# A change to a kernel

A Trainium2 kernel in raw Bass. Each change is traced through the code before it is run; then its result is given, and at the end why.

## The inputs

From the reference program:

~~~python
kernel_name = 'mk_gnn_resnorm_d1_gnn_r8_62d724'
~~~

The reference program's inputs, by name, type and shape:

~~~text
x: float32 [8192, 256]
src: int32 [131072]
dst: int32 [131072]
edge_attr_64: float32 [131072, 64]
L0_gnn_w_e: float32 [64, 256]
L0_gnn_b_e: float32 [256]
L0_gnn_w1: float32 [256, 256]
L0_gnn_b1: float32 [256]
L0_gnn_w2: float32 [256, 256]
L0_gnn_b2: float32 [256]
L0_gnn_bn1_g: float32 [256]
L0_gnn_bn1_b: float32 [256]
L0_gnn_in_w: float32 [768, 256]
L0_gnn_in_b: float32 [768]
L0_gnn_out_w: float32 [256, 256]
L0_gnn_out_b: float32 [256]
L0_gnn_bn2_g: float32 [256]
L0_gnn_bn2_b: float32 [256]
L0_gnn_m_w1: float32 [256, 512]
L0_gnn_m_b1: float32 [512]
L0_gnn_m_w2: float32 [512, 256]
L0_gnn_m_b2: float32 [256]
L0_gnn_bn3_g: float32 [256]
L0_gnn_bn3_b: float32 [256]
~~~

## The kernel

This version passes the check below. Parts that the changes do not touch are left out, as marked.

~~~python
from contextlib import ExitStack
import concourse.bass as bass
from concourse import mybir
fp32 = mybir.dt.float32
f32r = mybir.dt.float32r
i32 = mybir.dt.int32
ALU = mybir.AluOpType
ACT = mybir.ActivationFunctionType
AX = mybir.AxisListType
N, C, E, ED = 8192, 256, 131072, 64
H, NPG = 4, 32
DH = C // H
CC = C // 128
P = 128
TG = 8
GE = TG * P
NG = E // GE
PG = TG // 2
NP = NG * PG
IT = 32
GI = NG // IT
TI = GI * PG // 2
ND = NP // 2
NB = N // IT
NX = 8
NM = 8
NEA = 2
AHEAD = 3
XB = 32
XB_ROWS = N // XB // P
XB_PAIR = 2 * XB + 16
SLACK = 2
BN_SCALE = 1.0 / (1.0 + 1e-5) ** 0.5
LN_EPS = 1e-5
PER = N // NG
V_INB, V_B1, V_B2, V_G1, V_A1, V_OB, V_G2, V_A2, V_MB1, V_MB2, V_G3, V_A3 = (
    0, 6, 8, 10, 12, 14, 16, 18, 20, 24, 26, 28)
NV = 30
NODE_TURNS = 13
LAST_START = ND + 6
NODE_START = [TI * (j + 2) + 1 for j in range(IT - 1)] + [LAST_START]
TURNS = LAST_START + NODE_TURNS
def nodes_in(turn):
    return [(j, turn - at) for j, at in enumerate(NODE_START) if 0 <= turn - at < NODE_TURNS]
def heads_in(turn):
    return [(i, turn - TI * i - 1) for i in range(IT) if 1 <= turn - TI * i <= 2 * TI]
class Kept:
    pass
def gnn_layer(nc, t, out):
    k = Kept()
    k.t, k.out = t, out
    k.sum_dram = nc.dram_tensor("sum_dram", (N, C), fp32, kind="Internal").ap()
    k.oT_dram = nc.dram_tensor("oT_dram", (IT, P, CC, NB), fp32, kind="Internal").ap()
    k.xb_dram = nc.dram_tensor("xb_dram", (N, C), fp32, kind="Internal").ap()
    with ExitStack() as ctx:
        def sb(name, shape, dt=fp32):
            return ctx.enter_context(nc.sbuf_tensor(name, shape, dt))
        k.bank = [ctx.enter_context(nc.psum_tensor(f"bank{n}", [P, 512], fp32)) for n in range(6)]
        k.EA, k.G = k.bank[0:4], k.bank[4]
        k.both = ctx.enter_context(nc.psum_tensor("both", [P, 1024], fp32))
        k.X = [k.both[:, 0:512], k.bank[5], k.both[:, 512:1024]]
        k.aggT = sb("aggT", [P, CC, N])
        k.ident, k.iota = sb("ident", [P, P]), sb("iota", [P, P])
        k.even, k.eps = sb("even", [P, 1]), sb("eps", [P, 1])
        k.vecT = sb("vecT", [P, NV])
        k.s12 = sb("s12", [P, 8])
        k.c0, k.c3, k.mb1 = sb("c0", [P, CC]), sb("c3", [P, CC]), sb("mb1", [P, 4])
        k.fold = sb("fold", [P, CC])
        k.base_i, k.bad_i = sb("base_i", [P, P], i32), sb("bad_i", [P, 1], i32)
        k.lohi = sb("lohi", [P, 6])
        k.srcs = sb("srcs", [P, NG * TG], i32)
        k.rel = sb("rel", [P, NG, TG])
        k.weh, k.wel = sb("weh", [P, C], f32r), sb("wel", [P, C], f32r)
        k.be_rows, k.be_hl = sb("be_rows", [P, C]), sb("be_hl", [P, C], f32r)
        k.be_ones = sb("be_ones", [P, P], f32r)
        k.xrow = sb("xrow", [P, 2, XB_ROWS, C])
        k.iwT, k.owT = sb("iwT", [P, CC, 3 * C]), sb("owT", [P, CC, C])
        k.w1, k.w2 = sb("w1", [P, CC, C]), sb("w2", [P, CC, C])
        k.m1, k.m2 = sb("m1", [P, CC, 2 * C]), sb("m2", [P, 4, C])
        k.xg = sb("xg", [P, NX, 2 * C])
        k.ea, k.eahl = sb("ea", [P, NEA, 4 * P]), sb("eahl", [P, 2, 2, 4 * P], f32r)
        k.mh, k.ml = sb("mh", [P, NM, 2 * C], f32r), sb("ml", [P, NM, 2 * C], f32r)
        k.onehot = sb("onehot", [P, 2, TG, P], f32r)
        k.agg = sb("agg", [P, C])
        k.xT = sb("xT", [P, 3, CC, NB])
        k.qT, k.kT = sb("qT", [P, CC, NB]), sb("kT", [P, CC, NB])
        k.vn = sb("vn", [P, 2, C])
        k.dif, k.probT = sb("dif", [P, 2 * H, NPG]), sb("probT", [P, 2 * H, P])
        k.ex = k.prob = k.dif
        k.mx, k.sm, k.rs = sb("mx", [P, 2 * H]), sb("sm", [P, 2 * H]), sb("rs", [P, 2 * H])
        k.oT = sb("oT", [P, 2, CC, NB])
        k.h1, k.o, k.z = sb("h1", [P, CC, NB]), sb("o", [P, CC, NB]), sb("z", [P, CC, NB])
        k.h2 = sb("h2", [P, 4, NB])
        k.xn, k.y = sb("xn", [P, 1, 2, C]), sb("y", [P, 1, 2, C])
        k.dst_g = k.h2[:, :, :].rearrange("p c n -> p (c n)").bitcast(i32)
        k.dst_p = k.oT[:, :, :, :].rearrange("p a c (g t) -> p (a c g) t", t=TG).bitcast(i32)
        k.we = k.qT[:, 0, :]
        k.gammas = k.aggT[:, 0, N - 3 * C:N].rearrange("p (a c) -> p a c", c=C)
        k.r = k.y[:, 0, :, :]
        k.stats, k.mv = sb("stats", [P, 2, 6]), sb("mv", [P, 2, 2])
        k.logv, k.root = sb("logv", [P, 2]), sb("root", [P, 2])
        k.rstd, k.fix = sb("rstd", [P, 2]), sb("fix", [P, 2])
        program(nc, k)
def program(nc, k):
    t, EA, G, X = k.t, k.EA, k.G, k.X
    aggT, ident, vecT, s12 = k.aggT, k.ident, k.vecT, k.s12
    xg, ea, eahl, mh, ml, onehot = k.xg, k.ea, k.eahl, k.mh, k.ml, k.onehot
    with ExitStack() as ctx:
        def sem(name):
            return ctx.enter_context(nc.semaphore(name))
        s_src, s_src2, s_dstg, s_dstp = (sem(f"s_{n}_loaded") for n in (
            "src", "src_rest", "dst_groups", "dst_tiles"))
        s_we, s_vec, s_in, s_ow, s_w1, s_w2, s_m1, s_m2, s_gam = (
            sem(f"s_{n}_loaded") for n in ("we", "vectors", "in_w", "out_w", "w1", "w2",
                                           "m1", "m2", "gammas"))
        s_ber = sem("s_be_rows_loaded")
        s_xrow = [sem(f"s_x_part_{n}") for n in range(2)]
        s_xadd, s_xbst = sem("s_be_added"), [sem(f"s_xb_stored_{n}") for n in range(2)]
        s_ident, s_set, s_own = sem("s_ident"), sem("s_banks_set"), sem("s_setup_chain")
        s_base, s_baseT = sem("s_base_made"), sem("s_base_spread")
        s_scaled, s_fold, s_c0, s_mc = (sem(n) for n in ("s_weights_scaled", "s_v_bias_folded",
                                                         "s_c0_made", "s_m1_c0"))
        s_bias = sem("s_biases_made")
        s_ea = [sem(f"s_edge_attr_{n}") for n in range(NEA)]
        s_xg = [sem(f"s_gathered_{n}") for n in range(NX)]
        s_be = sem("s_be_split")
        s_seed, s_prod, s_mh, s_ml = (sem(n) for n in ("s_x_seeded", "s_ea_product", "s_msg_high",
                                                       "s_msg_low"))
        s_seg, s_agg, s_aggT, s_added = (sem(n) for n in (
            "s_group_summed", "s_agg_copied", "s_agg_transposed", "s_agg_added"))
        s_oh = sem("s_onehot_made")
        s_weh, s_wel = sem("s_we_high"), sem("s_we_low")
        s_eab, s_eah, s_eal = (sem(n) for n in ("s_ea_high_in_bank", "s_ea_high", "s_ea_low"))
        s_pre = [sem(f"s_agg_preloaded_{n}") for n in range(2)]
        s_xT = [sem(f"s_xT_loaded_{n}") for n in range(3)]
        s_qc, s_v, s_vc = sem("s_q_k_copied"), sem("s_v"), sem("s_v_copied")
        s_sc, s_dif, s_exp, s_prob, s_soft = (sem(n) for n in (
            "s_scores", "s_scores_shifted", "s_exp", "s_probs", "s_softmax_chain"))
        s_av, s_oc = sem("s_attention_out"), sem("s_attention_out_copied")
        s_ost = [sem(f"s_oT_stored_{n}") for n in range(2)]
        s_p1, s_h1, s_p2, s_o, s_z = (sem(n) for n in ("s_w1_product", "s_h1", "s_w2_product",
                                                       "s_out_made", "s_z"))
        s_p3, s_h2, s_p4 = sem("s_m1_product"), sem("s_h2"), sem("s_m2_product")
        s_xn = [sem(f"s_x_rows_{n}") for n in range(2)]
        s_r, s_st, s_mv, s_log, s_root, s_rs, s_y = (sem(n) for n in (
            "s_row", "s_stats", "s_variance", "s_log_variance", "s_root", "s_rstd_chain", "s_y"))
        s_out = [sem(f"s_out_stored_{n}") for n in range(2)]
        s_go = sem("s_general_go")
        g = General(sem)
        block = ctx.enter_context(nc.Block())
# ... lines 151 to 153 left out
        def _(sp):
            def load_ea(n):
                if n >= NEA:
                    sp.wait_ge(s_eah, n - NEA + 1)
                    sp.wait_ge(s_eal, n - NEA + 1)
                sp.dma_start(ea[:, n % NEA, :], t["ea"][n, :, :]).then_inc(s_ea[n % NEA], 16)
            def load_xT(i):
                if i >= 3:
                    sp.wait_ge(s_o, i - 2)
                    sp.wait_ge(s_v, i - 2)
                sp.dma_start(k.xT[:, i % 3, :, :], t["xT"][i, :, :, :]).then_inc(s_xT[i % 3], 16)
            def preload(i):
                if i >= 2:
                    sp.wait_ge(s_pre[i % 2], 16 * (i // 2))
                sp.dma_start(aggT[:, :, i * NB:(i + 1) * NB],
                             t["xT"][i, :, :, :]).then_inc(s_pre[i % 2], 16)
# ... lines 170 to 180 left out
            def load_part(m):
                if m >= 2:
                    sp.wait_ge(s_xbst[m % 2], 16 * (m // 2))
                sp.dma_start(k.xrow[:, m % 2, :, :], x_parts[m, :, :, :]).then_inc(s_xrow[m % 2], 16)
            for m in range(2):
                load_part(m)
            for turn in range(TURNS):
                i, p = turn // TI, turn % TI
                if turn == 0:
                    load_ea(2)
                if turn % 2 == 0 and turn // 2 + 3 < NG:
                    load_ea(turn // 2 + 3)
                m = turn
# ... lines 194 to 197 left out
                if 2 <= m + 1 < XB:
                    load_part(m + 1)
                if p == 3 and i + AHEAD < IT:
                    preload(i + AHEAD)
                if p == 5 and i + 1 < IT:
                    load_xT(i + 1)
                for h, step in heads_in(turn):
# ... lines 205 to 220 left out
            def stored():
                for n in range(2):
                    sp.wait_ge(s_out[n], 16 * (IT // 2))
                    sp.wait_ge(s_ost[n], 16 * (IT // 2))
            with sp.If(sp.value_load(k.bad_i[0:1, 0:1], min_val=0, max_val=1) > 0):
                stored()
                sp.sem_inc(s_go, 1)
# ... lines 228 to 230 left out
        def _(pool):
# ... lines 232 to 240 left out
            for q in range(NP):
# ... lines 242 to 250 left out
                for n in range(2):
# ... lines 252 to 256 left out
                    ).then_inc(s_xg[q % NX], 16)
            with pool.If(pool.value_load(k.bad_i[0:1, 0:1], min_val=0, max_val=1) > 0):
                pool.wait_ge(s_go, 1)
                general_pool(nc, k, g, pool)
        @block.scalar
        def _(act):
            nc.scalar.preload_act_table_set("natural_log_exp_and_others")
            act.dma_start(k.be_rows[:, :], t["be_rows"]).then_inc(s_ber, 16)
            act.dma_start(k.we[:, :], t["we"]).then_inc(s_we, 16)
            act.dma_start(vecT[:, :], t["vec"]).then_inc(s_vec, 16)
            act.dma_start(k.iwT[:, :, :], t["in_w"]).then_inc(s_in, 16)
            act.dma_start(k.gammas[:, :, :], t["gammas"]).then_inc(s_gam, 16)
# ... lines 269 to 273 left out
            def seed(q):
                act.wait_ge(s_xg[q % NX], 32 * (q // NX + 1))
                if q < 4:
                    act.wait_ge(s_set, 1)
                else:
                    act.wait_ge(s_ml, q - 3)
                if q % 4 == 2 and 6 <= q and q // 4 + 2 <= NG:
                    act.wait_ge(s_eal, q // 4 + 2)
                nc.scalar.copy(EA[q % 4][:, :], xg[:, q % NX, :]).then_inc(s_seed, 1)
            def high(q):
                act.wait_ge(s_prod, q // 2 + 1)
                nc.scalar.activation(mh[:, q % NM, :], EA[q % 4][:, :], ACT.Relu
                                     ).then_inc(s_mh, 1)
            def round_ea(n, bank):
                act.wait_ge(s_ea[n % NEA], 16 * (n // NEA + 1))
                nc.scalar.copy(bank[:, :].bitcast(f32r), ea[:, n % NEA, :]).then_inc(s_eab, 1)
            def high_ea(n):
                nc.scalar.copy(eahl[0:ED, n % 2, 0, :], ea[0:ED, n % NEA, :])
                nc.scalar.copy(eahl[ED:P, n % 2, 1, :], ea[ED:P, n % NEA, :]).then_inc(s_eah, 1)
            def copy_agg(n):
                act.wait_ge(s_seg, n + 1)
                nc.scalar.copy(k.agg[:, :], G[:, 0:C]).then_inc(s_agg, 1)
            def biased(to, of, bias, func):
                for c in range(CC):
                    ins = nc.scalar.activation(to[:, c, :], of[:, c * NB:(c + 1) * NB], func,
                                               bias=bias[:, c:c + 1])
                return ins
            def attention(i, step):
                if step == 4:
                    if i == 0:
                        act.wait_ge(s_vec, 16)
                    biased(k.kT, X[0], vecT[:, V_INB + 2:V_INB + 4], ACT.Identity)
                    biased(k.qT, X[2], vecT[:, V_INB:V_INB + 2], ACT.Identity).then_inc(s_qc, 1)
                if step == 6:
                    act.wait_ge(s_dif, i + 1)
                    nc.scalar.activation(k.ex[:, :, :], k.dif[:, :, :], ACT.Exp,
                                         scale=DH ** -0.5).then_inc(s_exp, 1)
                if step == 9:
                    if i == IT - 1:
                        act.wait_ge(s_v, i + 1)
                    nc.scalar.copy(k.vn[:, :, :].rearrange("p b c -> p (b c)"), X[0][:, :]
                                   ).then_inc(s_vc, 1)
                if step == 11:
                    if i == IT - 1:
                        act.wait_ge(s_av, i + 1)
                    if i >= 2:
                        act.wait_ge(s_ost[i % 2], 16 * (i // 2))
                    nc.scalar.copy(k.oT[:, i % 2, :, :].rearrange("p c n -> p (c n)"), X[1][:, :]
                                   ).then_inc(s_oc, 1)
            def node(j, step):
                A, B, L, M, D = (X[1], X[1], X[1], X[2], X[2]) if j < IT - 1 else (
                    EA[0], EA[1], EA[2], EA[0], EA[1])
                if step == 1:
                    if j >= IT - 2:
                        act.wait_ge(s_p1, j + 1)
                    biased(k.h1, A, vecT[:, V_B1:V_B1 + 2], ACT.Relu).then_inc(s_h1, 1)
                if step == 5:
                    act.wait_ge(s_o, j + 1)
                    if j == 0:
                        act.wait_ge(s_bias, 1)
                    if j >= IT - 2:
                        act.wait_ge(s_p4, j)
                    for c in range(CC):
                        ins = nc.scalar.activation(k.z[:, c, :], k.o[:, c, :], ACT.Identity,
                                                   bias=k.c3[:, c:c + 1], scale=s12[:, 4 + c:5 + c])
                    ins.then_inc(s_z, 1)
                if step in (7, 8):
                    half = step - 7
                    if j >= IT - 3:
                        act.wait_ge(s_p3, 2 * j + half + 1)
                    biased(k.h2[:, 2 * half:2 * half + 2, :], (L, M)[half],
                           k.mb1[:, 2 * half:2 * half + 2], ACT.Relu).then_inc(s_h2, 1)
                if step == 11:
                    act.wait_ge(s_mv, j + 1)
                    if j >= IT - 3:
                        act.wait_ge(s_rs, 3 * j)
                    nc.scalar.activation(k.logv[:, :], k.mv[:, :, 1], ACT.Ln, bias=k.eps[:, 0:1]
                                         ).then_inc(s_log, 1)
                    act.wait_ge(s_log, j + 1)
                    nc.scalar.activation(k.root[:, :], k.logv[:, :], ACT.Exp, scale=-0.5
                                         ).then_inc(s_root, 1)
            act.wait_ge(s_we, 16)
            nc.scalar.copy(k.weh[:, :], k.we[:, :]).then_inc(s_weh, 1)
            for n in range(2):
                round_ea(n, X[1 + n])
                high_ea(n)
                if n == 0:
                    seed(0)
                    seed(1)
            for turn in range(TURNS):
                a, b = 2 * turn, 2 * turn + 1
                for q in (a + 2, b + 2):
                    if q < NP:
                        seed(q)
                for q in (a, b):
                    if q < NP:
                        high(q)
                n = (turn + 3) // 2
                if turn % 2 == 1 and n < NG:
                    act.wait_ge(s_ml, a + 1)
                    round_ea(n, EA[a % 4])
                if turn % 2 == 1 and 3 <= turn <= 2 * NG + 1:
                    copy_agg(turn // 2 - 1)
                if turn % 2 == 1 and n < NG:
                    high_ea(n)
                for i, step in heads_in(turn):
                    attention(i, step)
                for j, step in nodes_in(turn):
                    node(j, step)
            with act.If(act.value_load(k.bad_i[0:1, 0:1], min_val=0, max_val=1) > 0):
                act.wait_ge(s_go, 1)
                general_scalar(nc, k, g, act)
        @block.vector
        def _(dve):
            made = [0]
            def step_of(ins):
                ins.then_inc(s_own, 1)
                made[0] += 1
            def settle():
                dve.wait_ge(s_own, made[0])
            def low_ea(n, bank):
                dve.wait_ge(s_eab, n + 1)
                nc.vector.tensor_tensor(eahl[ED:P, n % 2, 0, :], ea[0:ED, n % NEA, :],
                                        bank[0:ED, :], ALU.subtract)
                nc.vector.tensor_tensor(eahl[0:ED, n % 2, 1, :], ea[ED:P, n % NEA, :],
                                        bank[ED:P, :], ALU.subtract).then_inc(s_eal, 1)
            lo, hi, base, bad, span, off = (k.lohi[:, n:n + 1] for n in range(6))
            dve.wait_ge(s_ident, 4)
            step_of(nc.vector.tensor_copy(G[:, 2 * P:3 * P], k.iota[:, :]))
            nc.vector.tensor_scalar(k.be_ones[:, :], ident[:, :], 0.0, None, ALU.mult)
            nc.vector.memset(k.eps[:, :], LN_EPS)
            step_of(nc.vector.memset(k.probT[:, :, :], 0.0))
            dve.wait_ge(s_ber, 16)
            step_of(nc.vector.tensor_scalar(k.be_hl[:, :], k.be_rows[:, :], 0.0, None, ALU.mult))
            settle()
            for row in (0, 32):
                nc.vector.tensor_scalar(k.be_ones[row:row + 1, :], ident[row:row + 1, :], 0.0, 1.0,
                                        ALU.mult, ALU.add)
            step_of(nc.vector.tensor_copy(k.be_hl[0:1, :], k.be_rows[0:1, :]))
            settle()
# ... lines 414 to 418 left out
            low_ea(0, X[1])
            dve.wait_ge(s_dstg, 16)
            nc.vector.tensor_reduce(hi, k.dst_g[:, :], AX.X, ALU.max)
            step_of(nc.vector.tensor_reduce(lo, k.dst_g[:, :], AX.X, ALU.min))
            settle()
            step_of(nc.vector.tensor_scalar(base, lo, float(N - P), None, ALU.min))
            settle()
            nc.vector.tensor_tensor(span, hi, base, ALU.subtract)
            nc.vector.tensor_tensor(bad, lo, k.even[:, :], ALU.subtract)
            step_of(nc.vector.tensor_tensor(off, base, k.even[:, :], ALU.subtract))
            settle()
            nc.vector.tensor_scalar(span, span, float(P - 1), None, ALU.is_gt)
            nc.vector.tensor_scalar(bad, bad, float(-PER * SLACK), None, ALU.is_lt)
            step_of(nc.vector.tensor_scalar(off, off, float(AHEAD * NB - (GI - 1) * PER - P), None,
                                            ALU.is_gt))
            settle()
            step_of(nc.vector.tensor_tensor(bad, bad, span, ALU.max))
            settle()
            nc.vector.tensor_tensor(bad, bad, off, ALU.max).then_inc(s_base, 1)
            dve.wait_ge(s_baseT, 1)
            dve.wait_ge(s_dstp, 16)
            step_of(nc.vector.tensor_tensor(
                k.rel[:, :, :], k.dst_p[:, :, :],
                X[0][:, 0:P].unsqueeze(2).to_broadcast([P, NG, TG]), ALU.subtract))
            nc.vector.tensor_copy(k.base_i[:, :], X[0][:, 0:P])
            step_of(nc.vector.tensor_reduce(span, X[0][:, P:2 * P], AX.X, ALU.max))
            settle()
            nc.vector.tensor_copy(k.bad_i[:, :], span)
            def weights(turn):
                if turn == 1:
                    dve.wait_ge(s_gam, 16)
                    dve.wait_ge(s_ow, 16)
                    dve.wait_ge(s_w2, 16)
                    dve.wait_ge(s_m2, 16)
                    for n, (w, blocks) in enumerate(((k.w2, CC), (k.owT, CC), (k.m2, 4))):
                        ins = nc.vector.scalar_tensor_tensor(
                            w[:, :, :], w[:, :, :], BN_SCALE,
                            k.gammas[:, n:n + 1, :].to_broadcast([P, blocks, C]),
                            ALU.mult, ALU.mult)
                    ins.then_inc(s_scaled, 1)
                    dve.wait_ge(s_vec, 16)
                    for n, v in enumerate((V_G1, V_G2, V_G3)):
                        ins = nc.vector.tensor_scalar(s12[:, 2 * n:2 * n + 2], vecT[:, v:v + 2],
                                                      BN_SCALE, None, ALU.mult)
                    step_of(ins)
                if turn == 2:
                    settle()
                    nc.vector.tensor_tensor(s12[:, 6:8], s12[:, 0:2], s12[:, 2:4], ALU.add)
                    nc.vector.tensor_tensor(k.c0[:, :], s12[:, 0:2], vecT[:, V_B2:V_B2 + 2],
                                            ALU.mult)
                    nc.vector.tensor_tensor(k.fold[:, :], s12[:, 2:4], vecT[:, V_OB:V_OB + 2],
                                            ALU.mult)
                    step_of(nc.vector.tensor_tensor(k.c3[:, :], vecT[:, V_A1:V_A1 + 2],
                                                    vecT[:, V_A2:V_A2 + 2], ALU.add))
                    settle()
                    step_of(nc.vector.tensor_tensor(k.c0[:, :], k.c0[:, :], k.fold[:, :], ALU.add))
                    settle()
                    step_of(nc.vector.tensor_tensor(k.c0[:, :], k.c0[:, :], k.c3[:, :], ALU.add))
                    settle()
                    dve.wait_ge(s_fold, 1)
                    nc.vector.tensor_tensor(k.c0[:, :], k.c0[:, :], X[2][:, 0:2], ALU.add
                                            ).then_inc(s_c0, 1)
                    dve.wait_ge(s_c0, 1)
                    step_of(nc.vector.tensor_tensor(k.c3[:, :], k.c0[:, :],
                                                    vecT[:, V_MB2:V_MB2 + 2], ALU.add))
                    settle()
                    step_of(nc.vector.tensor_tensor(k.c3[:, :], k.c3[:, :], s12[:, 4:6], ALU.mult))
                    settle()
                    nc.vector.tensor_tensor(k.c3[:, :], k.c3[:, :], vecT[:, V_A3:V_A3 + 2],
                                            ALU.add)
                if turn == 3:
                    dve.wait_ge(s_mc, 1)
                    nc.vector.tensor_tensor(k.mb1[:, :], X[2][:, 4:8], vecT[:, V_MB1:V_MB1 + 4],
                                            ALU.add).then_inc(s_bias, 1)
            def low(q):
                dve.wait_ge(s_mh, q + 1)
                nc.vector.scalar_tensor_tensor(ml[:, q % NM, :], EA[q % 4][:, :], 0.0,
                                               mh[:, q % NM, :].bitcast(fp32), ALU.max,
                                               ALU.subtract).then_inc(s_ml, 1)
            def add_be(n):
                dve.wait_ge(s_xrow[n % 2], 16 * (n // 2 + 1))
                part = k.xrow[:, n % 2, :, :]
                nc.vector.tensor_tensor(
                    part, k.be_rows[:, :].unsqueeze(1).to_broadcast([P, XB_ROWS, C]), part, ALU.add).then_inc(s_xadd, 1)
            def make_onehot(n):
                nc.vector.tensor_tensor(
                    onehot[:, n % 2, :, :],
                    G[:, 2 * P:3 * P].unsqueeze(1).to_broadcast([P, TG, P]),
                    k.rel[:, n, :].unsqueeze(2).to_broadcast([P, TG, P]),
                    ALU.is_equal).then_inc(s_oh, 1)
            def add_agg(n):
                at = nc.vector.value_load(k.base_i[0:1, n:n + 1], min_val=0, max_val=N - P)
                dve.wait_ge(s_aggT, n + 1)
                if n == NG - 1:
                    dve.wait_ge(s_added, n)
                if n == 0:
                    for m in range(AHEAD - 1):
                        dve.wait_ge(s_pre[m], 16)
                block = n // GI + AHEAD - 1
                if n % GI == 0 and block < IT:
                    dve.wait_ge(s_pre[block % 2], 16 * (block // 2 + 1))
                window = aggT[:, :, bass.ds(at, P)]
                nc.vector.tensor_tensor(window,
                                        G[:, 0:C].rearrange("p (c n) -> p c n", n=P),
                                        window, ALU.add).then_inc(s_added, 1)
            def attention(i, step):
                quarter = [slice(n * NPG, (n + 1) * NPG) for n in range(P // NPG)]
                scores = k.both[:, :].rearrange("p (h n) -> p h n", n=P)
                if step == 5:
                    dve.wait_ge(s_sc, i + 1)
                    for g in quarter:
                        ins = nc.vector.tensor_reduce(k.mx[g, :], scores[g, :, g], AX.X, ALU.max)
                    ins.then_inc(s_soft, 1)
                    dve.wait_ge(s_soft, 4 * i + 1)
                    for g in quarter:
                        ins = nc.vector.tensor_tensor(
                            k.dif[g, :, :], scores[g, :, g],
                            k.mx[g, :].unsqueeze(2).to_broadcast([NPG, 2 * H, NPG]), ALU.subtract)
                    ins.then_inc(s_dif, 1)
                if step == 7:
                    if i == IT - 1:
                        dve.wait_ge(s_exp, i + 1)
                    nc.vector.tensor_reduce(k.sm[:, :], k.ex[:, :, :], AX.X, ALU.add
                                            ).then_inc(s_soft, 1)
                    dve.wait_ge(s_soft, 4 * i + 2)
                    nc.vector.reciprocal(k.rs[:, :], k.sm[:, :]).then_inc(s_soft, 1)
                    dve.wait_ge(s_soft, 4 * i + 3)
                    nc.vector.tensor_tensor(k.prob[:, :, :], k.ex[:, :, :],
                                            k.rs[:, :].unsqueeze(2).to_broadcast([P, 2 * H, NPG]),
                                            ALU.mult).then_inc(s_soft, 1)
                    dve.wait_ge(s_soft, 4 * i + 4)
                    for g in quarter:
                        ins = nc.vector.transpose(k.probT[g, :, g], k.prob[g, :, :])
                    ins.then_inc(s_prob, 1)
            def node(j, step):
                B, D = (X[1], X[2]) if j < IT - 1 else (EA[1], EA[1])
                if step == 4:
                    dve.wait_ge(s_p2, j + 1)
                    if j >= IT - 2:
                        dve.wait_ge(s_p3, 2 * j)
                        dve.wait_ge(s_z, j)
                    for c in range(CC):
                        ins = nc.vector.scalar_tensor_tensor(
                            k.o[:, c, :], k.xT[:, j % 3, c, :], s12[:, 6 + c:7 + c],
                            B[:, c * NB:(c + 1) * NB], ALU.mult, ALU.add)
                    ins.then_inc(s_o, 1)
                if step == 9:
                    dve.wait_ge(s_p4, j + 1)
                    dve.wait_ge(s_xn[j % 2], 16 * (j // 2 + 1))
                    if j >= 1:
                        dve.wait_ge(s_out[(j - 1) % 2], 16 * ((j + 1) // 2))
                    nc.vector.tensor_tensor(k.r[:, :, :].rearrange("p b c -> p (b c)"), D[:, :],
                                            k.xn[:, 0, :, :].rearrange("p b c -> p (b c)"),
                                            ALU.add).then_inc(s_r, 1)
                if step == 10:
                    dve.wait_ge(s_r, j + 1)
                    for b in range(2):
                        ins = nc.vector.bn_stats(k.stats[:, b, :], k.r[:, b, :])
                    ins.then_inc(s_st, 1)
                    dve.wait_ge(s_st, j + 1)
                    for b in range(2):
                        ins = nc.vector.bn_aggr(k.mv[:, b, :], k.stats[:, b, :])
                    ins.then_inc(s_mv, 1)
                if step == 11:
                    var = k.mv[:, :, 1]
                    dve.wait_ge(s_root, j + 1)
                    nc.vector.scalar_tensor_tensor(k.fix[:, :], k.root[:, :], -0.5, k.root[:, :],
                                                   ALU.mult, ALU.mult).then_inc(s_rs, 1)
                    dve.wait_ge(s_rs, 3 * j + 1)
                    nc.vector.scalar_tensor_tensor(k.fix[:, :], var, LN_EPS, k.fix[:, :],
                                                   ALU.add, ALU.mult).then_inc(s_rs, 1)
                    dve.wait_ge(s_rs, 3 * j + 2)
                    nc.vector.scalar_tensor_tensor(k.rstd[:, :], k.fix[:, :], 1.5, k.root[:, :],
                                                   ALU.add, ALU.mult).then_inc(s_rs, 1)
                    dve.wait_ge(s_rs, 3 * j + 3)
                    for b in range(2):
                        ins = nc.vector.tensor_scalar(k.y[:, 0, b, :], k.r[:, b, :],
                                                      k.mv[:, b, 0:1], k.rstd[:, b:b + 1],
                                                      ALU.subtract, ALU.mult)
                    ins.then_inc(s_y, 1)
# ... lines 599 to 601 left out
            for turn in range(TURNS):
                a, b = 2 * turn, 2 * turn + 1
                n = turn // 2
                if turn % 2 == 0 and n >= 1:
                    if 2 <= n < NG + 2:
                        add_agg(n - 2)
                    if n < NG:
                        make_onehot(n)
                if 1 <= turn < XB:
                    add_be(turn)
                for q in (a, b):
                    if q < NP:
                        low(q)
                if turn % 2 == 1 and (turn + 3) // 2 < NG:
                    low_ea((turn + 3) // 2, EA[a % 4])
                if turn < TI:
                    weights(turn)
                for i, step in heads_in(turn):
                    attention(i, step)
                for j, step in nodes_in(turn):
                    node(j, step)
            with dve.If(dve.value_load(k.bad_i[0:1, 0:1], min_val=0, max_val=1) > 0):
                dve.wait_ge(s_go, 1)
                general_vector(nc, k, g, dve)
        @block.tensor
        def _(pe):
            def product(to, blocks, stationary, moving, start=True, stop=True):
                for c in range(blocks):
                    ins = nc.tensor.matmul(to, stationary(c), moving(c),
                                           start=start and c == 0, stop=stop and c == blocks - 1)
                return ins
            pe.wait_ge(s_ident, 2)
            for b in EA:
# ... lines 635 to 644 left out
            def products(d):
                n, h = d // 2, d % 2
                if h == 0 and n < 2:
                    pe.wait_ge(s_eah, n + 1)
                    pe.wait_ge(s_eal, n + 1)
# ... lines 650 to 660 left out
                                                   start=False, stop=True, skip_group_check=True)
                ins.then_inc(s_prod, 1)
            def sum_group(n):
                if n == NG - 1:
                    pe.wait_ge(s_ml, NP)
                    pe.wait_ge(s_added, n)
                else:
                    pe.wait_ge(s_oh, n + 2)
                for tile in range(TG):
                    q, two = PG * n + tile // 2, tile % 2
                    for half in (mh, ml):
                        ins = nc.tensor.matmul(G[:, 0:C], onehot[:, n % 2, tile, :],
                                               half[:, q % NM, two * C:(two + 1) * C],
                                               start=tile == 0 and half is mh,
                                               stop=tile == TG - 1 and half is ml)
                ins.then_inc(s_seg, 1)
            def transpose_agg(n):
                pe.wait_ge(s_agg, n + 1)
                for c in range(CC):
                    ins = nc.tensor.transpose(G[:, c * P:(c + 1) * P],
                                              k.agg[:, c * P:(c + 1) * P], ident[:, :])
                ins.then_inc(s_aggT, 1)
            def weights(turn):
                if turn == 2:
                    pe.wait_ge(s_scaled, 1)
                    pe.wait_ge(s_vec, 16)
                    for b in range(CC):
                        ins = product(X[2][:, b:b + 1], CC,
                                      lambda c: k.owT[:, c, b * P:(b + 1) * P],
                                      lambda c: vecT[:, V_INB + 4 + c:V_INB + 5 + c])
                    ins.then_inc(s_fold, 1)
                if turn == 3:
                    pe.wait_ge(s_c0, 1)
                    pe.wait_ge(s_m1, 16)
                    for b in range(4):
                        ins = product(X[2][:, 4 + b:5 + b], CC,
                                      lambda c: k.m1[:, c, b * P:(b + 1) * P],
                                      lambda c: k.c0[:, c:c + 1])
                    ins.then_inc(s_mc, 1)
            def attention(i, step):
                xT = k.xT[:, i % 3, :, :]
                if step in (2, 3):
                    if step == 2:
                        pe.wait_ge(s_xT[i % 3], 16 * (i // 3 + 1))
                    if step == 3 and i >= 3:
                        pe.wait_ge(s_r, i - 2)
                    for n, b in ((1, 0),) if step == 2 else ((1, 1), (0, 0), (0, 1)):
                        if i == 0 and step == 2:
                            pe.wait_ge(s_in, 16)
                        if i >= 1 and step == 2:
                            pe.wait_ge(s_vc, i)
                        if i == 0 and n == 0 and b == 0:
                            pe.wait_ge(s_bias, 1)
                        o = n * C + b * P
                        product((X[2], X[0])[n][:, b * NB:(b + 1) * NB], CC,
                                lambda c: k.iwT[:, c, o:o + P], lambda c: xT[:, c, :])
                if step == 5:
                    pe.wait_ge(s_qc, i + 1)
                    for b in range(2):
                        row = slice(b * P, (b + 1) * P)
                        for h in range(H):
                            at, c = DH * (h % 2), h // 2
                            col = (2 * b + c) * P
                            ins = nc.tensor.matmul(X[2 * (h % 2)][:, col:col + P],
                                                   k.qT[at:at + DH, c, row], k.kT[at:at + DH, c, row],
                                                   start=True, stop=True)
                    ins.then_inc(s_sc, 1)
                if step in (7, 8):
                    b = step - 7
                    if b == 0:
                        pe.wait_ge(s_dif, i + 1)
                    ins = product(X[0][:, b * C:(b + 1) * C], CC,
                                  lambda c: xT[:, c, b * P:(b + 1) * P],
                                  lambda c: k.iwT[:, c, 2 * C:3 * C])
                    if b == 1:
                        ins.then_inc(s_v, 1)
                if step == 10:
                    if i == IT - 1:
                        pe.wait_ge(s_prob, i + 1)
                    if i >= 1:
                        pe.wait_ge(s_h1, i)
                    pe.wait_ge(s_vc, i + 1)
                    for b in range(2):
                        for h in range(H):
                            at, col = DH * (h % 2), h // 2 * NB + b * P
                            ins = nc.tensor.matmul(X[1][at:at + DH, col:col + P],
                                                   k.vn[:, b, h * DH:(h + 1) * DH],
                                                   k.probT[:, H * (h % 2) + 2 * b + h // 2, :],
                                                   start=True, stop=True)
                    ins.then_inc(s_av, 1)
            def node(j, step):
                A, B, L, M, D = (X[1], X[1], X[1], X[2], X[2]) if j < IT - 1 else (
                    EA[0], EA[1], EA[2], EA[0], EA[1])
                if step == 0:
                    if j == 0:
                        pe.wait_ge(s_w1, 16)
                    if j >= 1:
                        pe.wait_ge(s_h2, 2 * min(j, IT - 2) - 1)
                    pe.wait_ge(s_added, min(GI * (j + 1) + SLACK, NG))
                    for b in range(CC):
                        ins = product(A[:, b * NB:(b + 1) * NB], CC,
                                      lambda c: k.w1[:, c, b * P:(b + 1) * P],
                                      lambda c: aggT[:, c, j * NB:(j + 1) * NB])
                    ins.then_inc(s_p1, 1)
                if step == 4:
                    if j >= IT - 2:
                        pe.wait_ge(s_h1, j + 1)
                    pe.wait_ge(s_oc, min(j + 2, IT))
                    for b in range(CC):
                        to = B[:, b * NB:(b + 1) * NB]
                        product(to, CC, lambda c: k.owT[:, c, b * P:(b + 1) * P],
                                lambda c: k.oT[:, j % 2, c, :], stop=False)
                        ins = product(to, CC, lambda c: k.w2[:, c, b * P:(b + 1) * P],
                                      lambda c: k.h1[:, c, :], start=False)
                    ins.then_inc(s_p2, 1)
                if step in (6, 7):
                    half = step - 6
                    if half == 0:
                        pe.wait_ge(s_o, j + 1)
                    if j >= IT - 2 and half == 1:
                        pe.wait_ge(s_r, IT - 2)
                        pe.wait_ge(s_dif, IT)
                    for b in range(2):
                        col = (2 * half + b) * P
                        ins = product((L, M)[half][:, b * NB:(b + 1) * NB], CC,
                                      lambda c: k.m1[:, c, col:col + P], lambda c: k.o[:, c, :])
                    ins.then_inc(s_p3, 1)
                if step == 9:
                    if j >= IT - 3:
                        pe.wait_ge(s_z, j + 1)
                    pe.wait_ge(s_h2, 2 * j + 2)
                    for b in range(2):
                        row = slice(b * P, (b + 1) * P)
                        to = D[:, b * C:(b + 1) * C]
                        product(to, 4, lambda c: k.h2[:, c, row], lambda c: k.m2[:, c, :],
                                stop=False)
                        for c in range(CC):
                            ins = nc.tensor.matmul(to[:, c * P:(c + 1) * P], k.z[:, c, row],
                                                   ident[:, :], start=False, stop=c == CC - 1)
                    ins.then_inc(s_p4, 1)
            for turn in range(TURNS):
                if turn < ND:
                    products(turn)
                if turn % 2 == 1 and 3 <= turn <= 2 * NG + 1:
                    sum_group(turn // 2 - 1)
                if turn % 2 == 0 and 4 <= turn < 2 * NG + 4:
                    transpose_agg(turn // 2 - 2)
                if turn < TI:
                    weights(turn)
                for i, step in heads_in(turn):
                    attention(i, step)
                for j, step in nodes_in(turn):
                    node(j, step)
            with pe.If(pe.value_load(k.bad_i[0:1, 0:1], min_val=0, max_val=1) > 0):
                pe.wait_ge(s_go, 1)
                general_tensor(nc, k, g, pe)
class General:
    TILES, BLOCKS = E // P, N // P
# ... lines 819 to 825 left out
        self.turn, self.block, self.blockT, self.placed, self.wl = (sem(n) for n in (
            "s_general_turn", "s_block_loaded", "s_block_transposed", "s_block_placed",
            "s_we_rows"))
# ... lines 829 to 834 left out
    def buffers(k):
        b = Kept()
        rows = k.xg
        b.rows_x, b.rows_s, b.msg = rows[:, 0, 0:C], rows[:, 0, C:2 * C], rows[:, 1, 0:C]
        b.block_rows, b.we = rows[:, 1, C:2 * C], rows[:, 2, 0:C]
        b.same, b.same_low = rows[:, 2, C:C + P], rows[:, 2, C + P:C + 2 * P]
        b.below, b.feat, b.featT = rows[:, 3, 0:P], rows[:, 3, P:P + ED], rows[:, 3, 2 * P:3 * P]
        b.dst_f, b.to_f, b.earlier = (rows[:, 4, n:n + 1] for n in range(3))
        b.src_i, b.dst_i, b.to_i = (k.dst_g[:, n:n + 1] for n in range(3))
        return b
def general_sync(nc, k, g, sp):
    b, t = General.buffers(k), k.t
# ... lines 847 to 899 left out
def general_scalar(nc, k, g, act):
    b, X = General.buffers(k), k.X
    with act.Fori(0, g.TILES) as n:
        act.wait_ge(g.T, n + 1)
        nc.scalar.copy(b.featT[0:ED, :], k.bank[0][0:ED, 0:P]).then_inc(g.featT, 1)
    with act.Fori(0, IT) as j:
        act.wait_ge(g.p1, j + 1)
        for c in range(CC):
            ins = nc.scalar.activation(k.h1[:, c, :], X[2][:, c * NB:(c + 1) * NB], ACT.Relu,
                                       bias=k.vecT[:, V_B1 + c:V_B1 + c + 1])
        ins.then_inc(g.h1, 1)
        act.wait_ge(g.o, j + 1)
        for c in range(CC):
            ins = nc.scalar.activation(k.z[:, c, :], k.o[:, c, :], ACT.Identity,
                                       bias=k.c3[:, c:c + 1], scale=k.s12[:, 4 + c:5 + c])
        ins.then_inc(g.z, 1)
        act.wait_ge(g.p3, j + 1)
        for c in range(4):
            ins = nc.scalar.activation(k.h2[:, c, :], X[c // 2][:, c % 2 * NB:(c % 2 + 1) * NB],
                                       ACT.Relu, bias=k.mb1[:, c:c + 1])
        ins.then_inc(g.h2, 1)
        act.wait_ge(g.norm, 6 * j + 3)
        nc.scalar.activation(k.logv[:, :], k.mv[:, :, 1], ACT.Ln, bias=k.eps[:, 0:1]
                             ).then_inc(g.log, 1)
        act.wait_ge(g.log, j + 1)
        nc.scalar.activation(k.root[:, :], k.logv[:, :], ACT.Exp, scale=-0.5).then_inc(g.root, 1)
def general_vector(nc, k, g, dve):
    b, X, bank = General.buffers(k), k.X, k.bank
# ... lines 928 to 931 left out
    with dve.Fori(0, g.TILES) as n:
# ... lines 933 to 943 left out
        dve.wait_ge(g.chain, 4 * n + 3)
        nc.vector.scalar_tensor_tensor(b.to_f, b.earlier, float(N), b.dst_f, ALU.mult, ALU.add
                                       ).then_inc(g.chain, 1)
        dve.wait_ge(g.chain, 4 * n + 4)
        nc.vector.tensor_copy(b.to_i, b.to_f)
        dve.wait_ge(g.prod, n + 1)
        dve.wait_ge(g.x, 16 * n + 16)
        nc.vector.tensor_tensor(b.msg, bank[2][:, 0:C], b.rows_x, ALU.add).then_inc(g.msg, 1)
        dve.wait_ge(g.msg, 2 * n + 1)
        nc.vector.tensor_scalar(b.msg, b.msg, 0.0, None, ALU.max).then_inc(g.msg, 1)
        dve.wait_ge(g.sum, n + 1)
        dve.wait_ge(g.rows, 16 * n + 16)
        nc.vector.tensor_tensor(b.rows_s, bank[3][:, 0:C], b.rows_s, ALU.add).then_inc(g.new, 1)
    dve.sem_inc(g.placed, 1)
    with dve.Fori(0, g.BLOCKS) as n:
# ... lines 959 to 963 left out
    with dve.Fori(0, IT) as j:
        dve.wait_ge(g.p2, j + 1)
        dve.sem_inc(g.turn, 1)
        for c in range(CC):
            ins = nc.vector.scalar_tensor_tensor(k.o[:, c, :], k.xT[:, 0, c, :],
                                                 k.s12[:, 6 + c:7 + c],
                                                 X[1][:, c * NB:(c + 1) * NB], ALU.mult, ALU.add)
        ins.then_inc(g.o, 1)
        dve.wait_ge(g.p4, j + 1)
        nc.vector.tensor_tensor(k.r[:, :, :].rearrange("p b c -> p (b c)"), X[2][:, :],
                                k.xn[:, 0, :, :].rearrange("p b c -> p (b c)"), ALU.add
                                ).then_inc(g.norm, 1)
        dve.wait_ge(g.norm, 6 * j + 1)
# ... lines 977 to 989 left out
        dve.wait_ge(g.norm, 6 * j + 4)
        nc.vector.scalar_tensor_tensor(k.fix[:, :], var, LN_EPS, k.fix[:, :], ALU.add, ALU.mult
                                       ).then_inc(g.norm, 1)
        dve.wait_ge(g.norm, 6 * j + 5)
        nc.vector.scalar_tensor_tensor(k.rstd[:, :], k.fix[:, :], 1.5, k.root[:, :], ALU.add,
                                       ALU.mult).then_inc(g.norm, 1)
        dve.wait_ge(g.norm, 6 * j + 6)
# ... lines 997 to 1000 left out
def general_tensor(nc, k, g, pe):
    b, X, bank, ident = General.buffers(k), k.X, k.bank, k.ident
# ... lines 1003 to 1013 left out
    with pe.Fori(0, g.BLOCKS) as n:
# ... lines 1015 to 1019 left out
        ins.then_inc(g.blockT, 1)
    def product(to, blocks, stationary, moving, start=True, stop=True):
        for c in range(blocks):
            ins = nc.tensor.matmul(to, stationary(c), moving(c), start=start and c == 0,
                                   stop=stop and c == blocks - 1)
        return ins
    pe.wait_ge(g.placed, g.BLOCKS + 1)
    with pe.Fori(0, IT) as j:
        pe.wait_ge(g.nl, 48 * j + 48)
        pe.sem_inc(g.turn, 1)
        for n in range(CC):
            ins = product(X[2][:, n * NB:(n + 1) * NB], CC,
                          lambda c: k.w1[:, c, n * P:(n + 1) * P],
                          lambda c: k.aggT[:, c, bass.ds(j * NB, NB)])
# ... lines 1034 to 1036 left out
        for n in range(CC):
            to = X[1][:, n * NB:(n + 1) * NB]
            product(to, CC, lambda c: k.owT[:, c, n * P:(n + 1) * P],
                    lambda c: k.oT[:, 0, c, :], stop=False)
            ins = product(to, CC, lambda c: k.w2[:, c, n * P:(n + 1) * P],
                          lambda c: k.h1[:, c, :], start=False)
        ins.then_inc(g.p2, 1)
        pe.wait_ge(g.o, j + 1)
        pe.sem_inc(g.turn, 1)
        for n in range(4):
            ins = product(X[n // 2][:, n % 2 * NB:(n % 2 + 1) * NB], CC,
                          lambda c: k.m1[:, c, n * P:(n + 1) * P], lambda c: k.o[:, c, :])
        ins.then_inc(g.p3, 1)
# ... lines 1050 to 1052 left out
        for n in range(2):
            row = slice(n * P, (n + 1) * P)
            to = X[2][:, n * C:(n + 1) * C]
            product(to, 4, lambda c: k.h2[:, c, row], lambda c: k.m2[:, c, :], stop=False)
            for c in range(CC):
                ins = nc.tensor.matmul(to[:, c * P:(c + 1) * P], k.z[:, c, row], ident[:, :],
                                       start=False, stop=c == CC - 1)
        ins.then_inc(g.p4, 1)
def kernel(**inputs):
# ... lines 1062 to 1065 left out
    def w(name):
        return np.asarray(inputs["L0_gnn_" + name])
    def by_row(a):
        return a.reshape(-1, P, a.shape[-1]).transpose(1, 0, 2)
# ... lines 1070 to 1089 left out
    for name, a in laid.items():
        a = np.ascontiguousarray(a)
        arrays[f"in_{name}_dram"] = a
        t[name] = nc.dram_tensor(f"in_{name}_dram", a.shape, _mybir.dt.from_np(a.dtype),
                                 kind="ExternalInput").ap()
    out = nc.dram_tensor("out_0_dram", (N, C), fp32, kind="ExternalOutput").ap()
# ... lines 1096 to 1099 left out
~~~

## The check

Each version is built for the chip and then run in the instruction-level simulator with its race detector on. The run must end, and the outputs must be finite and agree with the reference within bounds. A version can fail by a data race, a semaphore race, a deadlock, NaN or inf, wrong values, a read of memory that it has not written, or a refusal by the build. The simulator fills memory that was never written with NaN and refuses most reads of bytes that still belong to an earlier tile. The race detector takes semaphore waits and drains, with what follows from them, as order. Queue order serves between TensorE's matmuls and transposes, except in the row-tile case below; on another engine it does not order a compute instruction's write after an earlier compute instruction's read, whatever the distance. It also counts as data races, when nothing orders them, two engines on one PSUM bank and 32-partition quadrant, reads included; two matmuls from different row tiles of one tiling mode into one bank and quadrant; and two Pool instructions in which different Q7 cores both read or both write the same 16 partitions, the cores being counted from each operand's start partition. A wait on an engine's compute instruction covers its earlier compute instructions. Most reads of SBUF or PSUM bytes last written under another tensor's name are refused, padding included.

## Change 1, to the kernel above

~~~diff
--- before.py
+++ after.py
@@ -29,7 +29,7 @@
 XB = 32
 XB_ROWS = N // XB // P
 XB_PAIR = 2 * XB + 16
-SLACK = 2
+SLACK = 1
 BN_SCALE = 1.0 / (1.0 + 1e-5) ** 0.5
 LN_EPS = 1e-5
 PER = N // NG
@@ -37,13 +37,13 @@
     0, 6, 8, 10, 12, 14, 16, 18, 20, 24, 26, 28)
 NV = 30
 NODE_TURNS = 13
-LAST_START = ND + 6
-NODE_START = [TI * (j + 2) + 1 for j in range(IT - 1)] + [LAST_START]
+LAST_START = ND + 3
+NODE_START = [TI * (j + 2) - 1 for j in range(IT - 1)] + [LAST_START]
 TURNS = LAST_START + NODE_TURNS
 def nodes_in(turn):
     return [(j, turn - at) for j, at in enumerate(NODE_START) if 0 <= turn - at < NODE_TURNS]
 def heads_in(turn):
-    return [(i, turn - TI * i - 1) for i in range(IT) if 1 <= turn - TI * i <= 2 * TI]
+    return [(i, turn - TI * i + 1) for i in range(IT) if 0 <= turn - TI * i + 1 < 2 * TI]
 class Kept:
     pass
 def gnn_layer(nc, t, out):
@@ -374,12 +374,12 @@
                     round_ea(n, EA[a % 4])
                 if turn % 2 == 1 and 3 <= turn <= 2 * NG + 1:
                     copy_agg(turn // 2 - 1)
-                if turn % 2 == 1 and n < NG:
-                    high_ea(n)
                 for i, step in heads_in(turn):
                     attention(i, step)
                 for j, step in nodes_in(turn):
                     node(j, step)
+                if turn % 2 == 0 and 2 <= turn // 2 + 1 < NG:
+                    high_ea(turn // 2 + 1)
             with act.If(act.value_load(k.bad_i[0:1, 0:1], min_val=0, max_val=1) > 0):
                 act.wait_ge(s_go, 1)
                 general_scalar(nc, k, g, act)
@@ -476,7 +476,7 @@
                     step_of(nc.vector.tensor_tensor(k.c0[:, :], k.c0[:, :], k.c3[:, :], ALU.add))
                     settle()
                     dve.wait_ge(s_fold, 1)
-                    nc.vector.tensor_tensor(k.c0[:, :], k.c0[:, :], X[2][:, 0:2], ALU.add
+                    nc.vector.tensor_tensor(k.c0[:, :], k.c0[:, :], X[1][:, 0:2], ALU.add
                                             ).then_inc(s_c0, 1)
                     dve.wait_ge(s_c0, 1)
                     step_of(nc.vector.tensor_tensor(k.c3[:, :], k.c0[:, :],
@@ -488,7 +488,7 @@
                                             ALU.add)
                 if turn == 3:
                     dve.wait_ge(s_mc, 1)
-                    nc.vector.tensor_tensor(k.mb1[:, :], X[2][:, 4:8], vecT[:, V_MB1:V_MB1 + 4],
+                    nc.vector.tensor_tensor(k.mb1[:, :], X[1][:, 4:8], vecT[:, V_MB1:V_MB1 + 4],
                                             ALU.add).then_inc(s_bias, 1)
             def low(q):
                 dve.wait_ge(s_mh, q + 1)
@@ -685,7 +685,7 @@
                     pe.wait_ge(s_scaled, 1)
                     pe.wait_ge(s_vec, 16)
                     for b in range(CC):
-                        ins = product(X[2][:, b:b + 1], CC,
+                        ins = product(X[1][:, b:b + 1], CC,
                                       lambda c: k.owT[:, c, b * P:(b + 1) * P],
                                       lambda c: vecT[:, V_INB + 4 + c:V_INB + 5 + c])
                     ins.then_inc(s_fold, 1)
@@ -693,7 +693,7 @@
                     pe.wait_ge(s_c0, 1)
                     pe.wait_ge(s_m1, 16)
                     for b in range(4):
-                        ins = product(X[2][:, 4 + b:5 + b], CC,
+                        ins = product(X[1][:, 4 + b:5 + b], CC,
                                       lambda c: k.m1[:, c, b * P:(b + 1) * P],
                                       lambda c: k.c0[:, c:c + 1])
                     ins.then_inc(s_mc, 1)
@@ -709,8 +709,6 @@
                             pe.wait_ge(s_in, 16)
                         if i >= 1 and step == 2:
                             pe.wait_ge(s_vc, i)
-                        if i == 0 and n == 0 and b == 0:
-                            pe.wait_ge(s_bias, 1)
                         o = n * C + b * P
                         product((X[2], X[0])[n][:, b * NB:(b + 1) * NB], CC,
                                 lambda c: k.iwT[:, c, o:o + P], lambda c: xT[:, c, :])
~~~

### Trace

1. Hunks in order.
 - `SLACK` 2 to 1: the `bad` threshold on DVE and the `s_added` wait of PE node step 0.
 - `LAST_START` 262 to 259; the other node starts 8j+17 to 8j+15; head step s of block i moves from turn 8i+s+1 to 8i+s-1. `TURNS` becomes 272.
 - ACT `high_ea(n)` moves from odd turn 2n-3 to the end of even turn 2n-2 (`eahl`, `ea`, `s_eah`).
 - DVE and PE weight products at turns 2 and 3 move from X[2] to X[1] (columns 0:2 and 4:8).
 - PE head 0 loses `pe.wait_ge(s_bias, 1)` before its first write of X[2].

2. `SLACK`. Constants: NG=128, GI=4, TI=8, PER=64. Does node j start too early? It now waits for `s_added` >= 4(j+1)+1, so the first group not covered is 4j+5. Taking `k.even` as 64 per group (its making is unseen), the check `bad, bad, float(-PER * SLACK)` lets through only lo >= 64(4j+5)-64 = 256(j+1), the first column after block j. The two uses of SLACK match. Group 4j+4 is added at DVE turn 8j+12, before turn 8j+15. The clamp to N-P = 8064 stays above 256·31 = 7936.

3. `high_ea`. Range: even turns 2 to 252 give n = 2 to 127; n = 0 and 1 are in the preamble, so none is lost. Does it overwrite `eahl[n%2]` while PE reads it for n-2? Those products end at d = 2n-3, and `high` at turn 2n-3 already waited for s_prod >= 2n-2. Does PE read it too early? products(2n) consumes seeds 4n and 4n+1, issued on ACT at turn 2n-1, after the new place; a wait on those seeds covers it (the `s_seed` line is in the omitted part). The data in `ea` was awaited by `round_ea(n)` on the same engine.

4. Can that move deadlock SP? At even turn T, `load_ea(T//2+3)` waits for s_eah >= T/2+2, which is now ACT's end of turn T instead of turn T-1. ACT at even turn T waits for DVE work of turn T-1 at most, among others: `s_dif` (step 5), `s_o` (step 4), `s_mv` (step 10). At T=2, SP waits for high_ea(2); DVE turn 1 uses part 1, loaded before SP's loop. At a middle trip T=30, DVE turn 29 uses part 29, issued at SP turn 28. load_xT(i) is issued at turn 8i-3 for PE turn 8i+1. No cycle appears in the printed lines; the head and node part of SP is omitted.

5. The tail with spacing 4: node 30 step s is at turn 255+s, node 31 at 259+s.
 - EA[0] is written at 259, after `sum_group(127)` at 257 waited for `s_ml` >= 512.
 - `h1` for 31 waits for `s_p1` 32, issued on PE after node 30's `s_p2` in turn 259, because nodes run in ascending j.
 - `k.o` for 31 waits for s_p3 >= 62 and s_z >= 31; `z` and `h2` for 31 follow s_p4 >= 31, from PE turn 264, which needs ACT turn 263 only.
 - EA[1] as D at 268 follows `s_o` 32, waited for at PE step 6.
 The tail holds.

6. X[1] as new place for the weight products. Its earlier users are round_ea(0) and low_ea(0). PE's products(0) waits for s_eal >= 1, so both are done before turn 2. The next writer of X[1] is head 0 step 10 at turn 9; seeds before it waited for `s_ml` of DVE turns after turn 3, so the DVE read of columns 4:8 is over.

7. The removed `s_bias` wait: X[2] is first written by head 0 step 3, now at turn 2. Its earlier users are round_ea(1) and the low half of edge group 1. products(2) runs first in that turn and, with h=0 and n=1, waits for s_eal >= 2. That closes X[2].

8. X[0] and head 0 step 2, now at turn 1 (before: turn 3). It writes `X[0][:, 0:256]` as `(X[2], X[0])[1]` with b=0. Who used X[0] before? The DVE preamble: after `dve.wait_ge(s_baseT, 1)` it reads `X[0][:, 0:P]` for `k.rel` and `k.base_i`, and `X[0][:, P:2 * P]` in the reduce into `span`. Which PE wait follows those reads?
 - Step 2 itself waits for `s_xT[0]` and `s_in`, both DMA loads.
 - products(0) waits for s_eah >= 1 and s_eal >= 1; `low_ea(0, X[1])` stands before the X[0] reads in DVE's program, so s_eal = 1 says nothing about them.
 - products(1) has h=1, so the printed waits are skipped. Its seeds 2 and 3 are issued on ACT at turn 0 behind `s_set` and the gathers; with q<4 they do not wait for `s_ml`.
 - products(2), with s_eal >= 2, comes one turn too late.

9. How was it ordered before? At turn 3, PE had passed `pe.wait_ge(s_scaled, 1)` in weights(2), and `s_scaled` is incremented by DVE at turn 1, after the preamble. It had also passed products(2). Both now follow step 2 in PE's queue. So the matmul into X[0] columns 0:256 is unordered with DVE reads of columns 0:128 and 128:256 in the same bank and quadrants. The Trainium skill's PSUM page says the chip does not arbitrate a TensorE write against a VectorE read there; a semaphore must keep them apart.

10. Could something else close it? `s_baseT` orders PE before DVE, the wrong direction. Lines 635 to 644 and 650 to 660 are omitted and could hold another wait; none printed does.

11. Other early moves. `k.qT`, an alias of `k.we`, is written by ACT at turn 3, after seeds waiting for `s_ml` of DVE's loop, which cover preamble reads of `we`. ACT step 4 at turn 3 gets its PE results through s_prod >= 4.

12. Weighing: SLACK, the tail, `high_ea`, X[1] and X[2] are covered. The move of head 0 step 2 ahead of `s_scaled` and s_eal >= 2 leaves X[0] open between PE and DVE, on every schedule as a missing order. The forecast is a data race on that PSUM bank, with the omitted PE lines as the remaining doubt.

Verdict before the run: it fails with a data race (chance of passing: 20 in 100).

### Result

The version failed with a data race.

~~~text
PsumBankConflict: PSUM bank conflict (core 0): PE WRITE(both) and the earlier DVE READ(both) both use PSUM bank 6, partitions 0-31, and nothing orders them: the earlier instruction is DVE instruction #26 and engine PE is only synchronized with DVE instructions through #23.
Prior Instruction I-9044 : DVE TensorReduce out=[dt.float32@lohi_set+4:[[6, 128], [1, 1]]] in=[dt.float32@both_set+128:[[1024, 128], [1, 128]]] op=AluOpType.max axis=AxisListType.X  update:S[s_setup_chain]++1
Current Instruction I-14162 :  PE Matmult wait:S[s_in_w_loaded]>=16 out=[dt.float32@both_set:[[1024, 128], [1, 256]]] in=[dt.float32@xT_set:[[1536, 128], [1, 256]], dt.float32@iwT_set+256:[[1536, 128], [1, 128]]] start_tensor_calc=True stop_tensor_calc=False tile_size=(128, 128) tile_position=(0, 0) 
~~~

## Trying a fix

Steps 8 and 9 found this: PE instruction I-14162, waiting on `s_in`, is head 0 step 2; DVE #26, I-9044, is the `span` reduce, while PE knows DVE through #23. A wait on `low(0)`, queued after all preamble reads, orders them without delaying the head's turn.

~~~diff
--- before.py
+++ after.py
@@ -708,4 +708,5 @@
                         if i == 0 and step == 2:
                             pe.wait_ge(s_in, 16)
+                            pe.wait_ge(s_ml, 1)
                         if i >= 1 and step == 2:
                             pe.wait_ge(s_vc, i)
~~~

`s_ml` reaches 1 at DVE's `low(0)`, after every preamble read of X[0], so the matmul follows them. `low(0)` needs only `high(0)`, which needs `products(0)`, already issued by PE, so no cycle appears in the printed lines. Later `s_ml` increments come from the same queue and are harmless. Remaining doubts are the omitted SP head and node lines and a tail race so far hidden; the printed waits there hold. Chance of passing: 82 in 100.

The patched version passed the check.

The run confirms that the wait on `s_ml` ends the conflict and that no later fault trips the check; the patched version was not run on a chip. It cures the fault, with slightly more order than needed: the product's overlap with `low(0)` is given up, where a wait for the increment that the `span` reduce already makes on `s_own` would do. "`low(0)` needs only `high(0)`" is false: it also stands behind the DVE preamble, and `high(0)` behind `seed(3)`.

## Why change 1 failed

The deciding rule is the check's: two engines on one PSUM bank and quadrant need an order. Before the change, `s_scaled` and `s_eal` gave it, both waited for ahead of this product. The Trainium skill's PSUM page says overlapping accesses raise a collision and corrupt reads, so a chip is exposed too. The matmul could also overwrite the bases before they are read.

The trace in hindsight. The forecast was right. Steps 8 and 9 decided it. One detail in step 4 is off: it lists `s_dif` among the waits of even ACT turns, but head step 6 falls on turn 8i+5, which is odd. The bound given there is not affected.

The first result settles step 10's doubt: no left-out PE line orders these reads. The `s_seed` wait in step 3, the rest of SP in step 4 and the preamble reads of `we` in step 11 rested on left-out lines. The patched version keeps the new head and node turns, `SLACK` and the moved `high_ea`, so the simulator raised nothing against them there. The trace named no second fault, and the run showed none.

To carry over. When a step is moved earlier in one engine's queue, list the waits it used to follow there, including those of neighbouring helpers such as `weights`. Then check that every earlier read or write by another engine in the PSUM bank and quadrants it writes, setup code included, is still ordered before it, directly or through other waits.
